# A change to a kernel

A Trainium2 kernel in raw Bass. Each change is traced through the code before it is run; then its result is given, and at the end why.

## The inputs

From the reference program:

~~~python
kernel_name = 'mk_macaron_d1_jaxref_r8_b58ce0'
_drawn_inputs = setup_inputs
def setup_inputs(seed: int=0):
    np.random.seed(seed)
    _w = jnp.asarray
    def _L0_attn_setup():
        import jax, jax.numpy as jnp
        import numpy as np
        D_MODEL, N_HEADS, N_KV, HEAD_DIM, D_LAT = (128, 8, 2, 128, 32)
        N_REP = N_HEADS // N_KV
        B, T = (2, 256)
        key = jax.random.key(seed)
        ks = jax.random.split(key, 8)
        s = lambda fan_in: 1.0 / np.sqrt(fan_in)
        return {'x': jax.random.normal(ks[0], (B, T, D_MODEL), jnp.float32), 'wq': jax.random.normal(ks[1], (D_MODEL, N_HEADS * HEAD_DIM), jnp.float32) * s(D_MODEL), 'wk_down': jax.random.normal(ks[2], (D_MODEL, N_KV * D_LAT), jnp.float32) * s(D_MODEL), 'wv_down': jax.random.normal(ks[3], (D_MODEL, N_KV * D_LAT), jnp.float32) * s(D_MODEL), 'wk_up': jax.random.normal(ks[4], (D_LAT, HEAD_DIM), jnp.float32) * s(D_LAT), 'wv_up': jax.random.normal(ks[5], (D_LAT, HEAD_DIM), jnp.float32) * s(D_LAT), 'wo': jax.random.normal(ks[6], (N_HEADS * HEAD_DIM, D_MODEL), jnp.float32) * s(N_HEADS * HEAD_DIM)}
    _L0_attn_in = _L0_attn_setup()
    def _L0_ffn_setup():
        import jax, jax.numpy as jnp
        import numpy as np
        TOP_K = 2
        EPS = 1e-10
        key = jax.random.key(seed)
        k1, k2, k3, k4 = jax.random.split(key, 4)
        B, S, H, E = (4, 256, 128, 8)
        tokens = jax.random.normal(k1, (B, S, H), dtype=jnp.float32)
        router_w = jax.random.normal(k2, (E, H), dtype=jnp.float32) * (1.0 / np.sqrt(H))
        router_b = jax.random.normal(k3, (E,), dtype=jnp.float32) * 0.01
        expert_weights = jax.random.normal(k4, (E, H, H), dtype=jnp.float32) * (1.0 / np.sqrt(H))
        return {'tokens': tokens, 'router_w': router_w, 'router_b': router_b, 'expert_weights': expert_weights}
    _L0_ffn_in = _L0_ffn_setup()
    _d = {'L0_attn_x': _L0_attn_in['x'], 'L0_attn_wq': _L0_attn_in['wq'], 'L0_attn_wk_down': _L0_attn_in['wk_down'], 'L0_attn_wv_down': _L0_attn_in['wv_down'], 'L0_attn_wk_up': _L0_attn_in['wk_up'], 'L0_attn_wv_up': _L0_attn_in['wv_up'], 'L0_attn_wo': _L0_attn_in['wo'], 'L0_ffn_router_w': _L0_ffn_in['router_w'], 'L0_ffn_router_b': _L0_ffn_in['router_b'], 'L0_ffn_expert_weights': _L0_ffn_in['expert_weights']}
    _x0 = _d['L0_attn_x']
    _d['L0_attn_x'] = jax.random.normal(jax.random.fold_in(jax.random.key(seed), 1), (4, 1024, 128), dtype=_x0.dtype)
    del _x0
    return _d
def setup_inputs(seed=0):
    import zlib
    import numpy as np
    out = dict(_drawn_inputs(seed))
    spreads = {}
    factors = {}
    for name, (base, spread) in spreads.items():
        noise = np.random.default_rng([zlib.crc32(name.encode()), seed]).standard_normal(out[name].shape)
        drawn = base * np.exp(spread * noise) if base else spread * noise
        out[name] = jnp.asarray(drawn.astype(out[name].dtype))
    for name, factor in factors.items():
        out[name] = (out[name] * factor).astype(out[name].dtype)
    return out
~~~

## The kernel

This version passes the check below. Parts that the changes do not touch are left out, as marked.

~~~python
from contextlib import ExitStack
import concourse.bass as bass
from concourse import mybir
F32 = mybir.dt.float32
F32R = mybir.dt.float32r
BF16 = mybir.dt.bfloat16
FP16 = mybir.dt.float16
ALU = mybir.AluOpType
ACT = mybir.ActivationFunctionType
AX = mybir.AxisListType
NB, T, D = 4, 1024, 128
P = 128
NT = T // P
CH = 512
NC = T // CH
TC = CH // P
NE = 8
NH, NKV, DL = 8, 2, 32
NR = NH // NKV
NU = NH * NC
SCALE = float(D) ** -0.5
LN_EPS = 1e-5
EPS = 1e-10
# ... lines 24 to 61 stand in the diff
    h, c = divmod(u, NC)
    return h * NBL + (TC - 1 if c == 0 else NBL - 1)
UNIT_ENDS = {last_block(u): u for u in range(NU)}
# ... lines 65 to 72 stand in the diff
def job_slot(j):
    return j * 3 // 2
JOB_AT = {job_slot(j): j for j in range(JOBS)}
ENTRIES = []
for _m in range(NS):
    if _m % NBL == MAX_LEAD - NBL - ROW_LEAD:
        ENTRIES.append(("row", _m // NBL - 1))
# ... lines 80 to 87 stand in the diff
    return not isinstance(b, int) or 0 <= b < NB
def need(engine, semaphore, value):
    if not isinstance(value, int) or value > 0:
        engine.wait_ge(semaphore, value)
# ... lines 92 to 112 left out
def macaron(nc, x, wq, wk_down, wv_down, wk_up, wv_up, wo, router_w, router_b, experts, out):
    ctx = ExitStack()
    with ctx:
        def sb(name, shape, dt=F32):
            return ctx.enter_context(nc.sbuf_tensor(name, shape, dt))
        def sem(name):
            return ctx.enter_context(nc.semaphore(name))
        def sems(name, n):
            return [sem(f"{name}{i}") for i in range(n)]
        bank = [ctx.enter_context(nc.psum_tensor(f"bank{i}", [P, CH], F32)) for i in range(8)]
# ... lines 123 to 127 left out
        half_power = sb("half_power", [P, NT])
# ... lines 129 to 140 left out
        down_hi = sb("down_hi", [P, 2 * NKV * DL], F32R)
        down_lo = sb("down_lo", [P, 2 * NKV * DL], F32R)
        we_hi = sb("we_hi", [P, NE * D], F32R)
        we_lo = sb("we_lo", [P, NE * D], F32R)
        rw_hi = sb("rw_hi", [P, NE], F32R)
        rw_lo = sb("rw_lo", [P, NE], F32R)
        wo_lat = sb("wo_lat", [P, NKV, D])
        x0 = sb("x0", [P, NT, D])
        x1 = sb("x1", [P, NT, D])
# ... lines 150 to 164 stand in the diff
        g_k = sb("g_k", [P, NT, NE])
# ... lines 166 to 173 stand in the diff
        k_lo = sb("k_lo", [NKV * DL, T], F32R)
# ... lines 175 to 191 stand in the diff
        const_step = sem("const_step")
        set_up = sem("set_up")
        prep_pe = sem("prep_pe")
# ... lines 195 to 197 left out
        bn_done = sems("bn_done", 3)
        stat_step = sems("stat_step", 3)
        rstd_step = sems("rstd_step", 3)
        xn_ready = sems("xn_ready", 3)
        xT_psum = sems("xT_psum", 3)
        xhi_ready = sems("xhi_ready", 3)
        xlo_ready = sems("xlo_ready", 3)
        logits_done = sems("logits_done", 2)
# ... lines 206 to 212 stand in the diff
        k_done = sem("k_done")
        v_done = sem("v_done")
        qhi_ready = sem("qhi_ready")
        qlo_ready = sem("qlo_ready")
# ... lines 217 to 223 stand in the diff
        m_merged = sem("m_merged")
        mT_psum = sem("mT_psum")
        mT_ready = sem("mT_ready")
        mlo_ready = sem("mlo_ready")
# ... lines 228 to 234 stand in the diff
        yT_ready = sem("yT_ready")
        attn_done = sem("attn_done")
        x2_ready = sem("x2_ready")
# ... lines 238 to 247 stand in the diff
            sp.dma_start(wk_up_sb[:], wk_up).then_inc(w_loaded, N_DMA)
            sp.dma_start(wv_up_sb[:], wv_up).then_inc(w_loaded, N_DMA)
            sp.dma_start(rw_sb[:], router_w).then_inc(w_loaded, N_DMA)
# ... lines 251 to 272 left out
            def slot(k, s):
# ... lines 274 to 281 left out
                if real(b):
                    if ls == STACK_1:
# ... lines 284 to 304 stand in the diff
        @block.gpsimd
        def _(pool):
            steps = [0]
            def step(ins):
                ins.then_inc(const_step, 1)
                steps[0] += 1
                pool.wait_ge(const_step, steps[0])
# ... lines 312 to 322 left out
            select(mask_kq[:], 0, [[1, P]], -1, ALU.is_ge, MASKED)
# ... lines 324 to 332 stand in the diff
                    h = ls // NBL
# ... lines 334 to 355 stand in the diff
            def copy(dst, src):
                return nc.scalar.activation(dst, src, ACT.Copy)
            act.wait_ge(w_loaded, 9 * N_DMA)
# ... lines 359 to 363 left out
            for n in range(2):
                act.wait_ge(prep_pe, 2 + n)
                copy(wqT[:, cols(n)], bank[1 + n][:]).then_inc(prep_act, 1)
            act.wait_ge(prep_pe, 4)
# ... lines 368 to 398 stand in the diff
            def slot(k, s):
                b, ls = at(k, s + ROW_LEAD)
# ... lines 401 to 407 left out
                if real(b):
# ... lines 409 to 411 left out
                    nc.scalar.activation(prob[:, ls % NP, 0:w], bank[ST + ls % NST][:, 0:w], ACT.Exp,
                                         scale=SCALE).then_inc(p_ready, 1)
            def front(b, s):
# ... lines 415 to 420 stand in the diff
                        need(act, stacked[h], b * N_DMA * (6 if h % NR == 0 else 3))
                    for c in range(NC):
                        act.wait_ge(k_done, b * NC + c + 1)
                        copy(k_hi[:, cols(c)], bank[FB + c][0:NKV * DL, :]).then_inc(khi_ready, 1)
                if 1 <= s - PROJ <= NKV * NC:
                    n = s - PROJ - 1
                    g, c = divmod(n, NC)
                    act.wait_ge(q_done, b * NKV * NC + n + 1)
# ... lines 429 to 435 stand in the diff
                if 0 <= n < NKV * NC:
                    g, c = divmod(n, NC)
                    act.wait_ge(yT_psum, b * NKV * NC + n + 1)
                    copy(yT[:, g, cols(c)], bank[FB + n % NFB][:]).then_inc(yT_ready, 1)
            def back(b, s):
# ... lines 441 to 446 stand in the diff
            V = nc.vector
# ... lines 448 to 457 stand in the diff
            dve.wait_ge(prep_act, 1)
            low(we_lo[:], we_sb[:], we_hi[:]).then_inc(prep_dve, 1)
            dve.wait_ge(prep_act, 2)
            low(down_lo[:], down_sb[:], down_hi[:]).then_inc(prep_dve, 1)
            dve.wait_ge(prep_act, 4)
            low(rw_lo[:], bank[0][:, 2 * DL:2 * DL + NE], rw_hi[:]).then_inc(prep_dve, 1)
# ... lines 464 to 475 stand in the diff
                        if n == 0:
                            dve.wait_ge(bn_done[l], (b + 1) * NT)
# ... lines 478 to 495 stand in the diff
                if n == 2:
# ... lines 497 to 504 stand in the diff
            logits = bank[FB][:, 0:NT * NE].rearrange("p (t e) -> p t e", t=NT)
            def routing(b, f, lo, hi):
                def step(n, op, *args, **kw):
                    if lo <= n < hi:
                        if n == 0:
                            dve.wait_ge(logits_done[f], b + 1)
                        else:
                            dve.wait_ge(gate_step[f], b * GATE_STEPS + n)
                        if n == 13:
                            dve.wait_ge(gate_exp[f], b + 1)
                        op(*args, **kw).then_inc(gate_step[f], 1)
# ... lines 516 to 538 left out
                step(20, V.reciprocal, r[6], r[6])
# ... lines 540 to 595 stand in the diff
                    u = UNIT_ENDS[ls]
# ... lines 597 to 609 stand in the diff
                if real(b) and ls % NBL == NBL - 1:
                    h = ls // NBL
                    dve.wait_ge(mx_red, b * NS + ls + 1)
# ... lines 613 to 615 left out
                if real(b):
                    h, (i, kc) = ls // NBL, MBLOCKS[ls % NBL]
                    w = min(CH, (i + 1) * P - kc * CH)
# ... lines 619 to 632 stand in the diff
            def front(b, s):
                if s == FRONT:
                    dve.wait_ge(x_loaded, (b + 1) * N_DMA)
# ... lines 636 to 642 stand in the diff
                        dve.wait_ge(khi_ready, b * NC + c + 1)
                        low(k_lo[:, cols(c)], bank[FB + c][0:NKV * DL, :], k_hi[:, cols(c)]).then_inc(klo_ready, 1)
                if 2 <= s - PROJ <= NKV * NC + 1:
                    n = s - PROJ - 2
                    g, c = divmod(n, NC)
# ... lines 648 to 654 stand in the diff
                    dve.wait_ge(attn_done, b * NC + c + 1)
                    if c == 0:
                        dve.wait_ge(kept, (b + 1) * N_DMA)
# ... lines 658 to 660 left out
            def back(b, s):
                if s == BACK:
                    dve.wait_ge(x2_ready, (b + 1) * NC)
# ... lines 664 to 670 stand in the diff
            mm = nc.tensor.matmul
# ... lines 672 to 686 left out
            for h in range(NH):
                g, r = divmod(h, NR)
                last = mm(bank[4][r * DL:(r + 1) * DL, g * D:(g + 1) * D], upT[:, DL:2 * DL], wo_sb[:, h, :],
                          start=True, stop=True)
# ... lines 691 to 708 stand in the diff
                last.then_inc(xT_psum[l], 1)
            def three(dst, lhs, rhs):
                mm(dst, lhs[0], rhs[0], start=True, stop=False)
                mm(dst, lhs[0], rhs[1], start=False, stop=False)
# ... lines 713 to 733 stand in the diff
                what, i = ENTRIES[(n - 2) % len(ENTRIES)]
# ... lines 735 to 740 left out
            def maximum(b, ls):
# ... lines 742 to 749 left out
                if diagonal:
                    last = mm(into[:, w - P:w], ident_b[:], mask_qk[:], start=False, stop=True)
                last.then_inc(mx_done, 1)
# ... lines 753 to 785 stand in the diff
                b, ls = at(k, s + ROW_LEAD)
# ... lines 787 to 802 left out
                for back_by in range(PV_LAG + PV_HOLD, PV_LAG - 1, -1):
                    b, ls = at(k, s - back_by)
# ... lines 805 to 825 stand in the diff
                    if n in (1, 2):
                        pe.wait_ge(klo_ready, b * NC + n)
# ... lines 828 to 844 stand in the diff
                        pe.wait_ge(yT_ready, b * NKV * NC + 1)
                    for i in range(TC):
                        last = nc.tensor.transpose(bank[FB + n % NFB][:, i * P:(i + 1) * P],
# ... lines 848 to 850 left out
                if n == NKV * NC:
                    pe.wait_ge(yT_ready, (b + 1) * NKV * NC)
                    for c in range(NC):
                        for i in range(TC):
                            t = c * TC + i
                            for g in range(NKV):
                                last = mm(bank[FB + c + 1][:, i * D:(i + 1) * D], yT[:, g, t * P:(t + 1) * P],
                                          wo_lat[:, g, :], start=g == 0, stop=g == NKV - 1)
                        last.then_inc(attn_done, 1)
            def back(b, s):
# ... lines 861 to 868 stand in the diff
def kernel(**inputs):
# ... lines 870 to 882 left out
~~~

## The check

Each version is built for the chip and then run in the instruction-level simulator with its race detector on. The run must end, and the outputs must be finite and agree with the reference within bounds. A version can fail by a data race, a semaphore race, a deadlock, NaN or inf, wrong values, a read of memory that it has not written, or a refusal by the build. The simulator fills memory that was never written with NaN and refuses most reads of bytes that still belong to an earlier tile. The race detector takes semaphore waits and drains, with what follows from them, as order. Queue order serves between TensorE's matmuls and transposes, except in the row-tile case below; on another engine it does not order a compute instruction's write after an earlier compute instruction's read, whatever the distance. It also counts as data races, when nothing orders them, two engines on one PSUM bank and 32-partition quadrant, reads included; two matmuls from different row tiles of one tiling mode into one bank and quadrant; and two Pool instructions in which different Q7 cores both read or both write the same 16 partitions, the cores being counted from each operand's start partition. A wait on an engine's compute instruction covers its earlier compute instructions. Most reads of SBUF or PSUM bytes last written under another tensor's name are refused, padding included.

## Change 1, to the kernel above

~~~diff
--- before.py
+++ after.py
@@ -24,38 +24,38 @@
 MASKED = -1e30
 MROW = 3 * DL
 KROWS = MROW + 2
-VCOLS = 3 * DL + 1
+VCOLS = DL + 1
 BLOCKS = [(c, j) for c in range(NC) for j in range(TC * (c + 1))]
 MBLOCKS = [(i, k) for i in range(NT) for k in range(i // TC + 1)]
 NBL = len(BLOCKS)
 NS = NH * NBL
 GS = NS // NKV
-MAX_LEAD = 22
-ROW_LEAD = 7
-PV_LAG = 4
+MAX_LEAD = 20
+ROW_LEAD = 6
+PV_LAG = 3
 PV_HOLD = 2
 NORM_LAG = PV_LAG + 1
 NP = 8
 NST = 2
 MX, ST, OB, FB = 0, 2, 4, 5
 NFB = 3
-CUT = 5
+CUT = 4
 JOIN = 5
 KEEP = 12
-FRONT = 11
-BACK = 62
-STACK_1, VPARTS_1 = 3, 3 + PV_LAG
-POWER, XN, XT, XLO = 4, 5, 6, 7
-LOGITS, ROUTE, Y, PICK = 9, 10, 11, 3
+FRONT = 5
+BACK = 39
+STACK_1, VALUES_1 = 3, 3 + PV_LAG
+POWER, XN, XT, XLO = 4, 6, 9, 10
+XT_STEP = 2
+LOGITS, ROUTE, PICK = 14, 16, 3
 ROUTE_SLOTS = 4
-LN1 = FRONT + Y + 28
-PROJ = LN1 + 9
+Y = [18, 34]
+LN1 = FRONT + Y[0] + 25
+PROJ = LN1 + XT + XT_STEP + 3
 STACK_0 = PROJ + 7
 STAT_STEPS = 7
 GATE_STEPS = 25
 N_DMA = 16
-TILE_STEPS = NE + 1
-COMB = NT * TILE_STEPS
 JOBS = 2 * NT
 CONST_STEPS = 9
 def last_block(u):
@@ -65,8 +65,9 @@
 def offset(s):
     c, j = BLOCKS[s % NBL]
     return max(0, j - TC * c) * P
-def on_pool(s):
-    return s % 24 != 23
+def diagonal(s):
+    c, j = BLOCKS[s % NBL]
+    return j >= TC * c
 def values_slot(s):
     n = BLOCKS[s % NBL][1]
     return s + max(0, PV_HOLD - n) + PV_LAG
@@ -80,8 +81,6 @@
     ENTRIES.append(("block", _m))
 ENTRY = {e: n for n, e in enumerate(ENTRIES)}
 assert len(ENTRIES) % 2 == 0
-def splits(s, pool):
-    return sum(on_pool(i) == pool for i in range(s + 1))
 def at(k, s):
     return k + s // NS if s // NS else k, s % NS
 def real(b):
@@ -150,15 +149,15 @@
         x1_kept = sb("x1_kept", [P, NT, D])
         x2 = sb("x2", [P, NT, D])
         x3 = sb("x3", [P, NT, D])
-        stats = sb("stats", [P, NT, 6])
-        neg_mean = sb("neg_mean", [P, NT])
-        diff = sb("diff", [P, NT])
-        var_eps = sb("var_eps", [P, NT])
-        rstd = sb("rstd", [P, NT])
-        shift = sb("shift", [P, NT])
+        stats = sb("stats", [P, 3, NT, 6])
+        neg_mean = sb("neg_mean", [P, 3, NT])
+        diff = sb("diff", [P, 3, NT])
+        var_eps = sb("var_eps", [P, 3, NT])
+        rstd = sb("rstd", [P, 3, NT])
+        shift = sb("shift", [P, 3, NT])
         xn = sb("xn", [P, NT, D])
-        xT_hi = sb("xT_hi", [P, T], F32R)
-        xT_lo = sb("xT_lo", [P, T], F32R)
+        xT_hi = sb("xT_hi", [P, 2, T], F32R)
+        xT_lo = sb("xT_lo", [P, 2, T], F32R)
         g_l = sb("g_l", [P, NT, NE])
         g_s = sb("g_s", [P, NT, NE])
         g_e = sb("g_e", [P, NT, NE])
@@ -166,8 +165,10 @@
         g_1 = sb("g_1", [P, NT, NE])
         g_2 = sb("g_2", [P, NT, NE])
         g_r = sb("g_r", [P, 8, NT])
-        gate = sb("gate", [P, NT, NE])
-        odd_sum = sb("odd_sum", [P, 2, D])
+        gate = sb("gate", [P, 2, NT, NE])
+        dve_sum = sb("dve_sum", [P, 2, 2, D])
+        scaled = sb("scaled", [P, 2, 2, 2, D])
+        pair_sum = sb("pair_sum", [P, 2, 2, D])
         q_hi = sb("q_hi", [P, NKV, T], F32R)
         q_lo = sb("q_lo", [P, NKV, T], F32R)
         k_hi = sb("k_hi", [NKV * DL, T], F32R)
@@ -175,17 +176,14 @@
         q_stack = sb("q_stack", [KROWS, NH, T], F32R)
         k_stack = sb("k_stack", [KROWS, NKV, T], F32R)
         v_lat = sb("v_lat", [P, NT, NKV, DL])
-        v_parts = sb("v_parts", [P, NT, NKV, VCOLS + 1], BF16)
-        v_rest = sb("v_rest", [P, NT, DL])
+        v_use = sb("v_use", [P, NT, NKV, VCOLS])
         m_part = sb("m_part", [P, NH, 2, NT])
         m_fin = sb("m_fin", [P, NH, NT])
         mT = sb("mT", [NT, NH, P])
         mT_hi = sb("mT_hi", [NT, NH, P], F32R)
         mT_lo = sb("mT_lo", [NT, NH, P], F32R)
         prob = sb("prob", [P, NP, CH])
-        prob_lo = sb("prob_lo", [P, NP, CH], FP16)
         rden = sb("rden", [P, 2, TC])
-        o_sum = sb("o_sum", [P, 2, TC, DL])
         y_lat = sb("y_lat", [P, NT, NH, DL])
         yT = sb("yT", [P, NKV, T])
         w_loaded = sem("w_loaded")
@@ -206,7 +204,10 @@
         gate_step = sems("gate_step", 2)
         gate_exp = sems("gate_exp", 2)
         y_done = sems("y_done", 2)
-        comb = sems("comb", 2)
+        dve_picked = sems("dve_picked", 2)
+        act_picked = sems("act_picked", 2)
+        pair_step = sems("pair_step", 2)
+        tile_done = sems("tile_done", 2)
         stored = sem("stored")
         kept = sem("kept")
         q_done = sem("q_done")
@@ -217,7 +218,7 @@
         khi_ready = sem("khi_ready")
         klo_ready = sem("klo_ready")
         v_ready = sem("v_ready")
-        v_step = sems("v_step", NKV)
+        v_placed = sems("v_placed", NKV)
         stacked = sems("stacked", NH)
         mx_done = sem("mx_done")
         mx_red = sem("mx_red")
@@ -228,7 +229,6 @@
         m_row = sems("m_row", 2)
         st_done = sem("st_done")
         p_ready = sem("p_ready")
-        split_done = {True: sem("split_pool"), False: sem("split_dve")}
         pv_done = sem("pv_done")
         norm_step = sem("norm_step")
         yT_psum = sem("yT_psum")
@@ -238,10 +238,12 @@
         CREDIT = 1
         def per_expert(ap):
             return ap.unsqueeze(2).to_broadcast([P, NT, NE])
-        def upper_half(s, w):
-            return prob[:, s % NP, :].bitcast(BF16)[:, 1:2 * w:2]
         def cols(c):
             return slice(c * CH, (c + 1) * CH)
+        def others_tiles(b, f):
+            if f == 0:
+                return (b - 2) * NT + CREDIT
+            return min(b + 3, NB) * NT if isinstance(b, int) else (b + 3) * NT
         block = ctx.enter_context(nc.Block())
         @block.sync
         def _(sp):
@@ -284,21 +286,23 @@
                         stack(b, 1)
                     if ls == KEEP:
                         need(sp, x2_ready, b * NC)
-                        sp.wait_ge(comb[0], (b + 1) * COMB)
+                        sp.wait_ge(tile_done[0], (b + 1) * NT)
                         sp.dma_start(x1_kept[:], x1[:]).then_inc(kept, N_DMA)
             def front(b, s):
                 if s == FRONT:
-                    need(sp, comb[0], b * COMB)
-                    sp.dma_start(x0[:], x[bass.ds(b, 1)].rearrange("o (t p) d -> p (o t) d", p=P))\
+                    tokens = x[bass.ds(b, 1)].rearrange("o (t p) d -> p (o t) d", p=P)
+                    need(sp, tile_done[0], b * NT)
+                    sp.dma_start(x0[:], tokens)\
                         .then_inc(x_loaded, N_DMA)
                 if s == STACK_0:
                     stack(b, 0)
             def join(b, s):
                 pass
             def back(b, s):
-                if s == BACK + Y + job_slot(JOBS - 1) + PICK + 2:
-                    sp.wait_ge(comb[1], (b + 1) * COMB + CREDIT)
-                    sp.dma_start(out[bass.ds(b, 1)].rearrange("o (t p) d -> p (o t) d", p=P), x3[:])\
+                if s == BACK + Y[1] + job_slot(JOBS - 1) + PICK + 1:
+                    tokens = out[bass.ds(b, 1)].rearrange("o (t p) d -> p (o t) d", p=P)
+                    sp.wait_ge(tile_done[1], (b + 1) * NT + CREDIT)
+                    sp.dma_start(tokens, x3[:])\
                         .then_inc(stored, N_DMA)
             timeline(sp, slot, front, join, back)
             sp.wait_ge(stored, NB * N_DMA + CREDIT)
@@ -324,9 +328,30 @@
             assert steps[0] == CONST_STEPS
             def norm_power(b, l):
                 pool.wait_ge(stat_step[l], (b + 1) * STAT_STEPS)
-                nc.gpsimd.tensor_tensor(rstd[:], var_eps[:], half_power[:], ALU.pow).then_inc(rstd_step[l], 1)
+                nc.gpsimd.tensor_tensor(rstd[:, l], var_eps[:, l], half_power[:], ALU.pow).then_inc(rstd_step[l], 1)
                 pool.wait_ge(rstd_step[l], b * 2 + 1)
-                nc.gpsimd.tensor_tensor(shift[:], neg_mean[:], rstd[:], ALU.mult).then_inc(rstd_step[l], 1)
+                nc.gpsimd.tensor_tensor(shift[:, l], neg_mean[:, l], rstd[:, l], ALU.mult).then_inc(rstd_step[l], 1)
+            def finish_tile(b, f, t, dst):
+                if t == 0:
+                    if f == 1:
+                        pool.wait_ge(stored, b * N_DMA + CREDIT)
+                    else:
+                        need(pool, kept, b * N_DMA)
+                both = pair_sum[:, t % 2]
+                step = b * 2 * NT + 2 * t
+                pool.wait_ge(act_picked[f], (b * JOBS + 2 * t + 2) * 2)
+                nc.gpsimd.tensor_tensor(both, scaled[:, t % 2, 0], scaled[:, t % 2, 1], ALU.add)\
+                    .then_inc(pair_step[f], 1)
+                pool.wait_ge(dve_picked[f], (b * JOBS + 2 * t + 2) * 2)
+                pool.wait_ge(pair_step[f], step + 1)
+                nc.gpsimd.tensor_tensor(both, both, dve_sum[:, t % 2], ALU.add).then_inc(pair_step[f], 1)
+                pool.wait_ge(pair_step[f], step + 2)
+                nc.gpsimd.tensor_tensor(dst[:, t, :], pair_sum[:, t % 2, 0], pair_sum[:, t % 2, 1], ALU.add)\
+                    .then_inc(tile_done[f], 1)
+            def expert_piece(b, f, n, dst):
+                j = JOB_AT.get(n - PICK)
+                if j is not None and j % 2:
+                    finish_tile(b, f, j // 2, dst)
             def slot(k, s):
                 b, ls = at(k, s + ROW_LEAD)
                 if ls % NBL == 0 and real(b):
@@ -334,22 +359,18 @@
                     pool.wait_ge(mT_ready, b * 2 * NH + 2 * h + 2)
                     nc.gpsimd.tensor_tensor(mT_lo[:, h, :], mT[:, h, :], mT_hi[:, h, :].bitcast(F32),
                                             ALU.subtract).then_inc(mlo_ready, 1)
-                b, ls = at(k, s)
-                if real(b) and on_pool(ls):
-                    w = CH - offset(ls)
-                    pool.wait_ge(p_ready, b * NS + ls + 1)
-                    nc.gpsimd.tensor_tensor(prob_lo[:, ls % NP, 0:w], prob[:, ls % NP, 0:w],
-                                            upper_half(ls, w), ALU.subtract).then_inc(split_done[True], 1)
             def front(b, s):
                 if s == FRONT + POWER:
                     norm_power(b, 0)
                 if s == LN1 + POWER:
                     norm_power(b, 1)
+                expert_piece(b, 0, s - FRONT - Y[0], x1)
             def join(b, s):
                 pass
             def back(b, s):
                 if s == BACK + POWER:
                     norm_power(b, 2)
+                expert_piece(b, 1, s - BACK - Y[1], x3)
             timeline(pool, slot, front, join, back)
         @block.scalar
         def _(act):
@@ -368,31 +389,52 @@
             copy(aq_hi[:], bank[3][:, 0:NH * DL]).then_inc(prep_act, 1)
             act.wait_ge(prep_pe, 5)
             copy(wo_lat[:].rearrange("p g n -> p (g n)"), bank[4][:, 0:NKV * D]).then_inc(prep_act, 1)
-            def normalise(b, l, src, c):
-                if c == 0:
+            def normalise(b, l, src, n):
+                if n == 0:
                     act.wait_ge(rstd_step[l], b * 2 + 2)
-                for t in range(c * TC, (c + 1) * TC):
-                    nc.scalar.activation(xn[:, t, :], src[:, t, :], ACT.Identity, bias=shift[:, t:t + 1],
-                                         scale=rstd[:, t:t + 1]).then_inc(xn_ready[l], 1)
+                    if l == 0:
+                        need(act, xT_psum[1], b * NC)
+                    elif l == 1:
+                        act.wait_ge(xT_psum[0], (b + 1) * NC)
+                        need(act, xT_psum[2], (b - 1) * NC)
+                    else:
+                        act.wait_ge(xT_psum[0], min(b + 3, NB) * NC if isinstance(b, int) else (b + 3) * NC)
+                        act.wait_ge(xT_psum[1], min(b + 2, NB) * NC if isinstance(b, int) else (b + 2) * NC)
+                for t in range(2 * n, 2 * n + 2):
+                    nc.scalar.activation(xn[:, t, :], src[:, t, :], ACT.Identity, bias=shift[:, l, t:t + 1],
+                                         scale=rstd[:, l, t:t + 1]).then_inc(xn_ready[l], 1)
             def high_part(b, l, c):
                 if c == 0:
                     if l == 0:
                         need(act, v_done, b)
-                        need(act, y_done[1], (b - 2) * JOBS + CREDIT)
                     elif l == 1:
                         act.wait_ge(y_done[0], (b + 1) * JOBS)
-                    elif isinstance(b, int):
-                        act.wait_ge(v_done, min(b + 3, NB))
+                    else:
                         act.wait_ge(y_done[1], b * JOBS + CREDIT)
-                    else:
-                        act.wait_ge(v_done, b + 3)
                 act.wait_ge(xT_psum[l], b * NC + c + 1)
-                copy(xT_hi[:, cols(c)], bank[FB + c][:]).then_inc(xhi_ready[l], 1)
+                copy(xT_hi[:, l // 2, cols(c)], bank[FB + c][:]).then_inc(xhi_ready[l], 1)
             def norm_piece(b, l, src, n):
-                if n in (XN, XN + 1):
+                if 0 <= n - XN < NT // 2:
                     normalise(b, l, src, n - XN)
-                if n in (XT, XT + 1):
-                    high_part(b, l, n - XT)
+                if n in (XT, XT + XT_STEP):
+                    high_part(b, l, (n - XT) // XT_STEP)
+            def expert_piece(b, f, n):
+                j = JOB_AT.get(n - PICK)
+                if j is None:
+                    return
+                t, half = divmod(j, 2)
+                if j == 0:
+                    act.wait_ge(gate_step[f], (b + 1) * GATE_STEPS)
+                    need(act, tile_done[1 - f], others_tiles(b, f))
+                if t < 2:
+                    need(act, tile_done[f], b * NT + f * CREDIT)
+                else:
+                    act.wait_ge(tile_done[f], b * NT + t - 1 + f * CREDIT)
+                act.wait_ge(y_done[f], b * JOBS + j + 1 + f * CREDIT)
+                for i in range(2):
+                    e = half * NE // 2 + 2 + i
+                    nc.scalar.activation(scaled[:, t % 2, half, i, :], bank[FB + j % NFB][:, (2 + i) * D:(3 + i) * D],
+                                         ACT.Copy, scale=gate[:, f, t, e:e + 1]).then_inc(act_picked[f], 1)
             def gate_exponent(b, f):
                 act.wait_ge(gate_step[f], b * GATE_STEPS + 3)
                 nc.scalar.activation(g_e[:], g_s[:], ACT.Exp).then_inc(gate_exp[f], 1)
@@ -415,6 +457,7 @@
                 norm_piece(b, 0, x0, s - FRONT)
                 if s == FRONT + ROUTE:
                     gate_exponent(b, 0)
+                expert_piece(b, 0, s - FRONT - Y[0])
                 norm_piece(b, 1, x1, s - LN1)
                 if s == PROJ:
                     for h in range(NH):
@@ -429,7 +472,7 @@
                     copy(q_hi[:, g, cols(c)], bank[FB + (n + 2) % NFB][:]).then_inc(qhi_ready, 1)
                 if s == PROJ + NKV * NC + 1:
                     act.wait_ge(v_done, b + 1)
-                    need(act, v_step[1], b * 4)
+                    need(act, v_placed[1], b)
                     copy(v_lat[:].rearrange("p t g l -> p (t g l)"), bank[FB][:]).then_inc(v_ready, 1)
             def join(b, s):
                 n = s - JOIN
@@ -441,6 +484,7 @@
                 norm_piece(b, 2, x2, s - BACK)
                 if s == BACK + ROUTE:
                     gate_exponent(b, 1)
+                expert_piece(b, 1, s - BACK - Y[1])
             timeline(act, slot, front, join, back)
         @block.vector
         def _(dve):
@@ -448,10 +492,10 @@
             for e in range(NE):
                 V.memset(rank[:, e:e + 1], float(NE - e)).then_inc(set_up, 1)
             V.memset(m_part[:], -3e38).then_inc(set_up, 1)
-            V.memset(v_parts[:, :, :, VCOLS - 1:VCOLS], 1.0).then_inc(set_up, 1)
+            V.memset(v_use[:, :, :, DL:VCOLS], 1.0).then_inc(set_up, 1)
             V.memset(k_stack[MROW:KROWS, :, :].bitcast(F32), -1.0).then_inc(set_up, 1)
             V.memset(g_r[:, 0, :], 0.0).then_inc(y_done[1], CREDIT)
-            V.memset(g_r[:, 1, :], 0.0).then_inc(comb[1], CREDIT)
+            V.memset(g_r[:, 1, :], 0.0).then_inc(tile_done[1], CREDIT)
             V.memset(g_r[:, 2, :], 0.0).then_inc(stored, CREDIT)
             def low(dst, src, hi):
                 return V.tensor_tensor(dst, src, hi.bitcast(F32), ALU.subtract)
@@ -464,12 +508,12 @@
             dve.wait_ge(prep_act, 7)
             low(aq_lo[:], bank[3][:, 0:NH * DL], aq_hi[:]).then_inc(prep_dve, 1)
             dve.wait_ge(set_up, NE + 3)
-            dve.wait_ge(comb[1], CREDIT)
+            dve.wait_ge(tile_done[1], CREDIT)
             dve.wait_ge(y_done[1], CREDIT)
             dve.wait_ge(stored, CREDIT)
             def halves(l, src, tiles):
                 for t in tiles:
-                    V.bn_stats(stats[:, t, :], src[:, t, :]).then_inc(bn_done[l], 1)
+                    V.bn_stats(stats[:, l, t, :], src[:, t, :]).then_inc(bn_done[l], 1)
             def statistics(b, l, lo, hi):
                 def step(n, op, *args, **kw):
                     if lo <= n < hi:
@@ -478,18 +522,18 @@
                         else:
                             dve.wait_ge(stat_step[l], b * STAT_STEPS + n)
                         op(*args, **kw).then_inc(stat_step[l], 1)
-                mean_e, sq_e, mean_o, sq_o = (stats[:, :, i] for i in (1, 2, 4, 5))
-                step(0, V.tensor_tensor, neg_mean[:], mean_e, mean_o, ALU.add)
-                step(1, V.tensor_tensor, diff[:], mean_e, mean_o, ALU.subtract)
-                step(2, V.tensor_tensor, diff[:], diff[:], diff[:], ALU.mult)
-                step(3, V.tensor_tensor, var_eps[:], sq_e, sq_o, ALU.add)
-                step(4, V.tensor_scalar, diff[:], diff[:], 0.25, LN_EPS, ALU.mult, ALU.add)
-                step(5, V.scalar_tensor_tensor, out=var_eps[:], in0=var_eps[:], scalar=1.0 / D, in1=diff[:],
+                mean_e, sq_e, mean_o, sq_o = (stats[:, l, :, i] for i in (1, 2, 4, 5))
+                step(0, V.tensor_tensor, neg_mean[:, l], mean_e, mean_o, ALU.add)
+                step(1, V.tensor_tensor, diff[:, l], mean_e, mean_o, ALU.subtract)
+                step(2, V.tensor_tensor, diff[:, l], diff[:, l], diff[:, l], ALU.mult)
+                step(3, V.tensor_tensor, var_eps[:, l], sq_e, sq_o, ALU.add)
+                step(4, V.tensor_scalar, diff[:, l], diff[:, l], 0.25, LN_EPS, ALU.mult, ALU.add)
+                step(5, V.scalar_tensor_tensor, out=var_eps[:, l], in0=var_eps[:, l], scalar=1.0 / D, in1=diff[:, l],
                      op0=ALU.mult, op1=ALU.add)
-                step(6, V.tensor_scalar, neg_mean[:], neg_mean[:], -0.5, None, ALU.mult)
+                step(6, V.tensor_scalar, neg_mean[:, l], neg_mean[:, l], -0.5, None, ALU.mult)
             def low_part(b, l, c):
                 dve.wait_ge(xhi_ready[l], b * NC + c + 1)
-                low(xT_lo[:, cols(c)], bank[FB + c][:], xT_hi[:, cols(c)]).then_inc(xlo_ready[l], 1)
+                low(xT_lo[:, l // 2, cols(c)], bank[FB + c][:], xT_hi[:, l // 2, cols(c)]).then_inc(xlo_ready[l], 1)
             def norm_piece(b, l, src, n):
                 if l != 1 and n in (0, 1):
                     halves(l, src, range(n * TC, (n + 1) * TC))
@@ -497,8 +541,8 @@
                     statistics(b, l, 0, 4)
                 if n == 3:
                     statistics(b, l, 4, STAT_STEPS)
-                if n in (XLO, XLO + 1):
-                    low_part(b, l, n - XLO)
+                if n in (XLO, XLO + XT_STEP):
+                    low_part(b, l, (n - XLO) // XT_STEP)
             r = [g_r[:, i, :] for i in range(8)]
             rank_b = rank[:].unsqueeze(1).to_broadcast([P, NT, NE])
             bias_b = rb_sb[:].unsqueeze(1).to_broadcast([P, NT, NE])
@@ -540,56 +584,36 @@
                 step(21, V.tensor_scalar, r[7], r[5], EPS, 1.0, ALU.mult, ALU.add)
                 step(22, V.tensor_tensor, r[7], r[7], r[6], ALU.mult)
                 step(23, V.tensor_tensor, r[7], r[7], r[4], ALU.mult)
-                step(24, V.tensor_tensor, gate[:], g_l[:], per_expert(r[7]), ALU.mult)
-            def combine(b, f, j, src, dst):
+                step(24, V.tensor_tensor, gate[:, f], g_l[:], per_expert(r[7]), ALU.mult)
+            def combine(b, f, j, src):
                 t, half = divmod(j, 2)
-                done = b * COMB + f * CREDIT + t * TILE_STEPS
                 if j == 0:
                     dve.wait_ge(gate_step[f], (b + 1) * GATE_STEPS)
-                    if f == 1:
-                        dve.wait_ge(stored, b * N_DMA + CREDIT)
+                    need(dve, tile_done[1 - f], others_tiles(b, f))
+                if t < 2:
+                    need(dve, tile_done[f], b * NT + f * CREDIT)
+                else:
+                    dve.wait_ge(tile_done[f], b * NT + t - 1 + f * CREDIT)
+                dve.wait_ge(y_done[f], b * JOBS + j + 1 + f * CREDIT)
+                for e in range(2):
+                    y = bank[FB + j % NFB][:, e * D:(e + 1) * D]
+                    w = gate[:, f, t, half * NE // 2 + e:half * NE // 2 + e + 1]
+                    acc = dve_sum[:, t % 2, e, :]
+                    if half:
+                        dve.wait_ge(dve_picked[f], (b * JOBS + j) * 2 - 1 + e)
+                    if half == 0 and e == 1:
+                        ins = V.tensor_scalar(acc, y, w, None, ALU.mult)
                     else:
-                        need(dve, kept, b * N_DMA)
-                dve.wait_ge(y_done[f], b * JOBS + j + 1 + f * CREDIT)
-                for e in range(NE // 2):
-                    ee = half * NE // 2 + e
-                    if ee >= 2:
-                        dve.wait_ge(comb[f], done + ee - 1)
-                    y = bank[FB + j % NFB][:, e * D:(e + 1) * D]
-                    w = gate[:, t, ee:ee + 1]
-                    odd = odd_sum[:, t % 2, :]
-                    if ee == 1:
-                        ins = V.tensor_scalar(odd, y, w, None, ALU.mult)
-                    else:
-                        acc = odd if ee % 2 else dst[:, t, :]
-                        ins = V.scalar_tensor_tensor(out=acc, in0=y, scalar=w, in1=acc if ee else src[:, t, :],
+                        ins = V.scalar_tensor_tensor(out=acc, in0=y, scalar=w, in1=acc if half else src[:, t, :],
                                                      op0=ALU.mult, op1=ALU.add)
-                    ins.then_inc(comb[f], 1)
-            def finish_tile(b, f, t, dst):
-                dve.wait_ge(comb[f], b * COMB + f * CREDIT + t * TILE_STEPS + NE)
-                V.tensor_tensor(dst[:, t, :], dst[:, t, :], odd_sum[:, t % 2, :], ALU.add).then_inc(comb[f], 1)
+                    ins.then_inc(dve_picked[f], 1)
             def expert_piece(b, f, n, src, dst):
                 if n - PICK in JOB_AT:
-                    combine(b, f, JOB_AT[n - PICK], src, dst)
-                j = JOB_AT.get(n - PICK - 1)
-                if j is not None and j % 2:
-                    finish_tile(b, f, j // 2, dst)
-                j = JOB_AT.get(n - PICK - 2)
+                    combine(b, f, JOB_AT[n - PICK], src)
+                j = JOB_AT.get(n - PICK - 3)
                 if j is not None and j % 2 and f == 0:
-                    dve.wait_ge(comb[0], b * COMB + (j // 2 + 1) * TILE_STEPS)
+                    dve.wait_ge(tile_done[0], b * NT + j // 2 + 1)
                     halves(1, dst, [j // 2])
-            def value_parts(b, g):
-                part = [v_parts[:, :, g, n * DL:(n + 1) * DL] for n in range(3)]
-                if g == 0:
-                    dve.wait_ge(v_ready, b + 1)
-                need(dve, pv_done, (b - 1) * NS + (g + 1) * GS)
-                V.tensor_copy(part[0], v_lat[:, :, g, :]).then_inc(v_step[g], 1)
-                dve.wait_ge(v_step[g], b * 4 + 1)
-                V.tensor_tensor(v_rest[:], v_lat[:, :, g, :], part[0], ALU.subtract).then_inc(v_step[g], 1)
-                dve.wait_ge(v_step[g], b * 4 + 2)
-                V.tensor_copy(part[1], v_rest[:]).then_inc(v_step[g], 1)
-                dve.wait_ge(v_step[g], b * 4 + 3)
-                V.tensor_tensor(part[2], v_rest[:], part[1], ALU.subtract).then_inc(v_step[g], 1)
             def slot(k, s):
                 b, ls = at(k, s - NORM_LAG)
                 if real(b) and ls in UNIT_ENDS:
@@ -597,13 +621,11 @@
                     h, c = divmod(u, NC)
                     dve.wait_ge(pv_done, b * NS + ls + 1)
                     o = bank[OB][:, 0:TC * VCOLS].rearrange("p (t v) -> p t v", t=TC)
-                    V.tensor_reduce(out=o_sum[:, u % 2], in_=o[:, :, 0:3 * DL].rearrange("p t (n l) -> p t l n", n=3),
-                                    op=ALU.add, axis=AX.X).then_inc(norm_step, 1)
-                    V.reciprocal(rden[:, u % 2, :], o[:, :, 3 * DL]).then_inc(norm_step, 1)
-                    dve.wait_ge(norm_step, b * 3 * NU + 3 * u + 2)
+                    V.reciprocal(rden[:, u % 2, :], o[:, :, DL]).then_inc(norm_step, 1)
+                    dve.wait_ge(norm_step, b * 2 * NU + 2 * u + 1)
                     if u == 0:
                         need(dve, yT_psum, b * NKV * NC)
-                    V.tensor_tensor(y_lat[:, c * TC:(c + 1) * TC, h, :], o_sum[:, u % 2],
+                    V.tensor_tensor(y_lat[:, c * TC:(c + 1) * TC, h, :], o[:, :, 0:DL],
                                     rden[:, u % 2, :].unsqueeze(2).to_broadcast([P, TC, DL]), ALU.mult)\
                         .then_inc(norm_step, 1)
                 b, ls = at(k, s + MAX_LEAD - 1)
@@ -619,14 +641,13 @@
                     dve.wait_ge(mx_done, b * NS + ls + 1)
                     V.reduce_max(m_part[:, h, kc, i:i + 1], bank[MX + ENTRY["block", ls] % 2][:, 0:w], AX.X).then_inc(mx_red, 1)
                 b, ls = at(k, s)
-                if real(b) and not on_pool(ls):
-                    w = CH - offset(ls)
-                    dve.wait_ge(p_ready, b * NS + ls + 1)
-                    V.tensor_tensor(prob_lo[:, ls % NP, 0:w], prob[:, ls % NP, 0:w], upper_half(ls, w),
-                                    ALU.subtract).then_inc(split_done[False], 1)
-                b, ls = at(k, s)
-                if real(b) and ls == VPARTS_1:
-                    value_parts(b, 1)
+                if real(b) and ls == VALUES_1:
+                    place_values(b, 1)
+            def place_values(b, g):
+                if g == 0:
+                    dve.wait_ge(v_ready, b + 1)
+                need(dve, pv_done, (b - 1) * NS + (g + 1) * GS)
+                V.tensor_copy(v_use[:, :, g, 0:DL], v_lat[:, :, g, :]).then_inc(v_placed[g], 1)
             def route_slice(b, f, n):
                 per = -(-GATE_STEPS // ROUTE_SLOTS)
                 routing(b, f, n * per, min(GATE_STEPS, (n + 1) * per))
@@ -636,7 +657,7 @@
                 norm_piece(b, 0, x0, s - FRONT)
                 if 0 <= s - FRONT - ROUTE < ROUTE_SLOTS:
                     route_slice(b, 0, s - FRONT - ROUTE)
-                expert_piece(b, 0, s - FRONT - Y, x0, x1)
+                expert_piece(b, 0, s - FRONT - Y[0], x0, x1)
                 norm_piece(b, 1, x1, s - LN1)
                 if s == PROJ + 1:
                     for c in range(NC):
@@ -648,7 +669,7 @@
                     dve.wait_ge(qhi_ready, b * NKV * NC + n + 1)
                     low(q_lo[:, g, cols(c)], bank[FB + (n + 2) % NFB][:], q_hi[:, g, cols(c)]).then_inc(qlo_ready, 1)
                 if s == STACK_0:
-                    value_parts(b, 0)
+                    place_values(b, 0)
             def join(b, s):
                 c = s - JOIN - NKV * NC - 1
                 if 0 <= c < NC:
@@ -664,7 +685,7 @@
                 norm_piece(b, 2, x2, s - BACK)
                 if 0 <= s - BACK - ROUTE < ROUTE_SLOTS:
                     route_slice(b, 1, s - BACK - ROUTE)
-                expert_piece(b, 1, s - BACK - Y, x2, x3)
+                expert_piece(b, 1, s - BACK - Y[1], x2, x3)
             timeline(dve, slot, front, join, back)
         @block.tensor
         def _(pe):
@@ -691,18 +712,19 @@
             last.then_inc(prep_pe, 1)
             pe.wait_ge(prep_act, 8)
             pe.wait_ge(prep_dve, 4)
+            def bank_freed(f, jobs):
+                need(pe, dve_picked[f], jobs * 2)
+                need(pe, act_picked[f], jobs * 2)
             def transposes(b, l, c):
                 if l == 0 and c == 0:
-                    need(pe, comb[1], (b - 2) * COMB + CREDIT)
                     need(pe, v_ready, b)
                     need(pe, qlo_ready, b * NKV * NC)
                     need(pe, x2_ready, (b - 1) * NC)
-                if l == 2 and c == 0 and isinstance(b, int):
-                    need(pe, comb[1], b * COMB + CREDIT)
+                if l == 1 and c == 0:
+                    need(pe, gate_step[1], (b - 2) * GATE_STEPS + 1)
+                if l == 2 and c == 0:
+                    bank_freed(0, (min(b + 3, NB) if isinstance(b, int) else b + 3) * JOBS)
                     pe.wait_ge(x2_ready, (b + 1) * NC)
-                if l == 2 and c == 0 and not isinstance(b, int):
-                    pe.wait_ge(v_ready, b + 3)
-                    pe.wait_ge(qlo_ready, (b + 3) * NKV * NC)
                 pe.wait_ge(xn_ready[l], b * NT + (c + 1) * TC)
                 for i in range(TC):
                     last = nc.tensor.transpose(bank[FB + c][:, i * P:(i + 1) * P], xn[:, c * TC + i, :], ident[:])
@@ -713,21 +735,24 @@
                 return mm(dst, lhs[1], rhs[0], start=False, stop=True)
             def both(hi, lo, *at):
                 return hi[at], lo[at]
-            def x_part(t):
-                return both(xT_hi, xT_lo, slice(None), slice(t * P, (t + 1) * P))
+            def x_part(f, t):
+                return both(xT_hi, xT_lo, slice(None), f, slice(t * P, (t + 1) * P))
             def router(b, f, l):
                 pe.wait_ge(xlo_ready[l], (b + 1) * NC)
                 for t in range(NT):
-                    last = three(bank[FB][:, t * NE:(t + 1) * NE], x_part(t), (rw_hi[:], rw_lo[:]))
+                    last = three(bank[FB][:, t * NE:(t + 1) * NE], x_part(f, t), (rw_hi[:], rw_lo[:]))
                 last.then_inc(logits_done[f], 1)
             def expert_products(b, f, j):
                 t, half = divmod(j, 2)
                 if j >= NFB:
-                    t0, half0 = divmod(j - NFB, 2)
-                    pe.wait_ge(comb[f], b * COMB + f * CREDIT + t0 * TILE_STEPS + (half0 + 1) * NE // 2)
+                    bank_freed(f, b * JOBS + j - NFB + 1)
                 elif j == 0:
                     pe.wait_ge(gate_step[f], b * GATE_STEPS + 1)
-                three(bank[FB + j % NFB][:], x_part(t), both(we_hi, we_lo, slice(None), cols(half)))\
+                    if f == 1:
+                        batches = min(b + 3, NB) if isinstance(b, int) else b + 3
+                        pe.wait_ge(v_ready, batches)
+                        pe.wait_ge(qlo_ready, batches * NKV * NC)
+                three(bank[FB + j % NFB][:], x_part(f, t), both(we_hi, we_lo, slice(None), cols(half)))\
                     .then_inc(y_done[f], 1)
             def bank_of(b, entry):
                 n = ENTRY[entry]
@@ -753,33 +778,26 @@
             def scores(b, ls):
                 h, (c, j) = ls // NBL, BLOCKS[ls % NBL]
                 off = offset(ls)
-                w = CH - off
-                diagonal = j >= TC * c
                 if ls % NBL == 0:
                     pe.wait_ge(m_row[h % 2], (b * NH // 2 + h // 2 + 1) * 2 * N_DMA)
                 need(pe, p_ready, b * NS + ls - NST + 1)
-                last = mm(bank[ST + ls % NST][:, 0:w], k_stack[:, h // NR, j * P:(j + 1) * P],
-                          q_stack[:, h, c * CH + off:(c + 1) * CH], start=True, stop=not diagonal)
-                if diagonal:
+                last = mm(bank[ST + ls % NST][:, 0:CH - off], k_stack[:, h // NR, j * P:(j + 1) * P],
+                          q_stack[:, h, c * CH + off:(c + 1) * CH], start=True, stop=not diagonal(ls))
+                if diagonal(ls):
                     last = mm(bank[ST + ls % NST][:, 0:P], ident_b[:], mask_kq[:], start=False, stop=True)
                 last.then_inc(st_done, 1)
             def values(b, ls):
                 h, (c, j) = ls // NBL, BLOCKS[ls % NBL]
                 off = offset(ls)
-                w = CH - off
                 first, final = j == 0, ls in UNIT_ENDS
                 if ls % GS == 0:
-                    pe.wait_ge(v_step[ls // GS], (b + 1) * 4)
-                mine = on_pool(ls)
-                pe.wait_ge(split_done[mine], b * splits(NS - 1, mine) + splits(ls, mine))
+                    pe.wait_ge(v_placed[ls // GS], b + 1)
+                pe.wait_ge(p_ready, b * NS + ls + 1)
                 if first:
-                    need(pe, norm_step, (b * NU + h * NC + c) * 3)
-                v = v_parts[:, j, h // NR, 0:VCOLS]
-                hi = upper_half(ls, w)
+                    need(pe, norm_step, (b * NU + h * NC + c) * 2)
                 for n, i in enumerate(range(off // P, TC)):
-                    acc = bank[OB][:, i * VCOLS:(i + 1) * VCOLS]
-                    mm(acc, hi[:, n * P:(n + 1) * P], v, start=first and i == 0, stop=False, skip_group_check=True)
-                    last = mm(acc, prob_lo[:, ls % NP, n * P:(n + 1) * P], v, start=False,
+                    last = mm(bank[OB][:, i * VCOLS:(i + 1) * VCOLS], prob[:, ls % NP, n * P:(n + 1) * P],
+                              v_use[:, j, h // NR, :], start=first and i == 0,
                               stop=final and i == TC - 1, skip_group_check=True)
                 last.then_inc(pv_done, 1)
             def slot(k, s):
@@ -805,21 +823,21 @@
                     if real(b) and values_slot(ls) == ls + back_by:
                         values(b, ls)
             def norm_piece(b, l, n):
-                if n in (XT, XT + 1):
-                    transposes(b, l, n - XT)
+                if n in (XT, XT + XT_STEP):
+                    transposes(b, l, (n - XT) // XT_STEP)
             def front(b, s):
                 norm_piece(b, 0, s - FRONT)
                 if s == FRONT + LOGITS:
                     router(b, 0, 0)
-                if s - FRONT - Y in JOB_AT:
-                    expert_products(b, 0, JOB_AT[s - FRONT - Y])
+                if s - FRONT - Y[0] in JOB_AT:
+                    expert_products(b, 0, JOB_AT[s - FRONT - Y[0]])
                 norm_piece(b, 1, s - LN1)
                 nk = NKV * DL
                 if s == PROJ:
                     pe.wait_ge(xlo_ready[1], (b + 1) * NC)
                     for c in range(NC):
                         three(bank[FB + c][0:nk, :], (down_hi[:, 0:nk], down_lo[:, 0:nk]),
-                              both(xT_hi, xT_lo, slice(None), cols(c))).then_inc(k_done, 1)
+                              both(xT_hi, xT_lo, slice(None), 0, cols(c))).then_inc(k_done, 1)
                 if 1 <= s - PROJ <= NKV * NC:
                     n = s - PROJ - 1
                     g, c = divmod(n, NC)
@@ -828,17 +846,19 @@
                     elif n == 3:
                         pe.wait_ge(qlo_ready, b * NKV * NC + 1)
                     three(bank[FB + (n + 2) % NFB][:], both(aq_hi, aq_lo, slice(None), slice(g * P, (g + 1) * P)),
-                          both(xT_hi, xT_lo, slice(None), cols(c))).then_inc(q_done, 1)
+                          both(xT_hi, xT_lo, slice(None), 0, cols(c))).then_inc(q_done, 1)
                 if s == PROJ + NKV * NC + 1:
                     pe.wait_ge(qlo_ready, b * NKV * NC + 2)
                     for t in range(NT):
-                        last = three(bank[FB][:, t * nk:(t + 1) * nk], x_part(t), (down_hi[:, nk:], down_lo[:, nk:]))
+                        last = three(bank[FB][:, t * nk:(t + 1) * nk], x_part(0, t), (down_hi[:, nk:], down_lo[:, nk:]))
                     last.then_inc(v_done, 1)
             def join(b, s):
                 n = s - JOIN
                 if n == 0:
-                    pe.wait_ge(norm_step, (b + 1) * NU * 3)
-                    need(pe, comb[1], b * COMB + CREDIT)
+                    pe.wait_ge(norm_step, (b + 1) * NU * 2)
+                    need(pe, tile_done[1], b * NT + CREDIT)
+                    pe.wait_ge(v_ready, min(b + 2, NB) if isinstance(b, int) else b + 2)
+                    pe.wait_ge(qlo_ready, (min(b + 2, NB) if isinstance(b, int) else b + 2) * NKV * NC)
                 if 0 <= n < NKV * NC:
                     g, c = divmod(n, NC)
                     if n == NFB:
@@ -861,8 +881,8 @@
                 norm_piece(b, 2, s - BACK)
                 if s == BACK + LOGITS:
                     router(b, 1, 2)
-                if s - BACK - Y in JOB_AT:
-                    expert_products(b, 1, JOB_AT[s - BACK - Y])
+                if s - BACK - Y[1] in JOB_AT:
+                    expert_products(b, 1, JOB_AT[s - BACK - Y[1]])
             timeline(pe, slot, front, join, back)
 _INS = ["L0_attn_x", "L0_attn_wq", "L0_attn_wk_down", "L0_attn_wv_down", "L0_attn_wk_up", "L0_attn_wv_up",
         "L0_attn_wo", "L0_ffn_router_w", "L0_ffn_router_b", "L0_ffn_expert_weights"]
~~~

### Trace

1. Diff inventory, in order.
- Constants: VCOLS 97 to 33, MAX_LEAD 20, ROW_LEAD 6, PV_LAG 3, FRONT 5, BACK 39, XN 6, XT 9, XLO 10, XT_STEP 2, ROUTE 16, Y [18, 34], LN1, PROJ.
- Helpers: `diagonal` added; `on_pool` and `splits` removed.
- Buffers: `stats` to `shift` per norm; `xT_hi`/`xT_lo` and `gate` per FFN; `dve_sum`, `scaled`, `pair_sum`, `v_use` added; `v_parts`, `prob_lo`, `o_sum` removed.
- Semaphores: `dve_picked`, `act_picked`, `pair_step`, `tile_done`, `v_placed` added; `comb`, `v_step`, `split_done` removed.
- SP: waits move to `tile_done`.
- Pool: `finish_tile` added, split work removed.
- ACT: new norm waits, and `expert_piece` reading banks 5..7.
- DVE: `combine` takes two experts per half, tile statistics move, `place_values` added, normalisation takes two ops.
- PE: `bank_freed`, new waits in transposes, experts and join, and one fp32 product per tile of a value block.

2. Constants by hand. NBL = 4 + 8 = 12, NS = 96, JOBS = 16. `job_slot(15)` = 45 // 2 = 22. FRONT + Y[0] = 23, LN1 = 5 + 18 + 25 = 48, PROJ = 48 + 9 + 2 + 3 = 62, BACK + Y[1] = 73. The store falls at 73 + 22 + 3 + 1 = 99. The old one fell at 62 + 11 + 22 + 3 + 2 = 100, also past 96, so the timeline already carries such slots over. Its lines are left out.

3. Values path. `v_use` gets its ones column from the memset at `DL:VCOLS`, and columns 0..31 from `place_values` before `v_placed[g]`. PE waits `v_placed[ls // GS] >= b + 1`. The overwrite waits `pv_done` at (b-1)*NS + (g+1)*GS, the group's last read. `v_lat` is overwritten only after `v_placed[1] >= b`, a later DVE instruction than group 0's copy. Four accumulators of 33 columns fill 132 of 512. One start at j = 0, i = 0 clears the bank's bits, so the other accumulators overwrite on first touch. Both operands are fp32 in SBUF. Closed.

4. Normalisation. `V.reciprocal` is the first of two `norm_step` increments per unit; the multiply waits `b * 2 * NU + 2 * u + 1`. PE's next unit waits `(b * NU + h * NC + c) * 2`, so bank 4 is not rewritten early. Can `rden[:, u % 2]` be overwritten while read? Unit u follows `pv_done`, whose PE block waited for unit u-1's multiply; that covers u-2. The multiply has one PSUM tensor, which is legal.

5. Pool sums. For t = 0 the pool waits `act_picked` at (b*16 + 2)*2, which is 4 for b = 0: two jobs, two increments each. `dve_picked` has the same count. Reuse of `scaled[:, t % 2]` and `dve_sum[:, t % 2]` at t = 2 waits `tile_done` = b*8 + 1, tile 0. At t = 7 it waits b*8 + 6, tile 5. The two FFNs share the buffers, and `need(..., tile_done[1 - f], others_tiles(b, f))` separates them. In `combine` half 1, (bJ + j)*2 - 1 + e names exactly the half-0 result being accumulated. The SBUF traffic holds.

6. Expert banks in PSUM. PE writes job j as one 512-column bank: `three(bank[FB + j % NFB][:], ...)`, then increments `y_done[f]`. DVE does `dve.wait_ge(y_done[f], b * JOBS + j + 1 + f * CREDIT)` and reads `bank[FB + j % NFB][:, e * D:(e + 1) * D]` for e = 0, 1. ACT does `act.wait_ge(y_done[f], ...)` with the same value and reads `bank[FB + j % NFB][:, (2 + i) * D:(3 + i) * D]`. Do the disjoint columns matter? For b = 0, f = 0, j = 0 both engines wait `y_done[0] >= 1` and both touch bank 5, all 128 partitions: DVE columns 0..255, ACT columns 256..511. The Trainium skill's PSUM page says that ScalarE and VectorE on one bank and quadrant at once collide, reads against reads and disjoint columns included.

7. Could another wait order that pair? ACT's other waits are `gate_step[0] >= 25`, `tile_done[1]` (skipped, since -16 + 1 is negative) and `tile_done[0]` (skipped at 0). DVE's are the same set. Neither waits for the other's pick of job j. `tile_done[f]` reaches back only to tile t-2: at j = 7 (t = 3, bank 6) it is b*8 + 2, tiles 0 and 1. At j = 15 (bank 5) it is tile 5. `bank_freed` orders PE's rewrite after both readers, but not the readers between themselves. The old version had DVE alone reading these banks, under `comb`. The pair is unordered for all 16 jobs, each FFN and each batch.

8. LN1 statistics. `halves(1, dst, [j // 2])` now runs when `n - PICK - 3` is a job slot. Tile 7 needs n = 22 + 6 = 28, slot 23 + 28 = 51. `if n == 2:` followed by `statistics(b, l, 0, 4)` falls at slot LN1 + 2 = 50, and its first step waits `bn_done[l] >= (b + 1) * NT`. Does another engine raise `bn_done[1]`? Only the DVE's `bn_stats` does. Tile 6 (job 13, slot 19) adds the seventh at n = 25, slot 48. With slots issued in ascending order, the DVE at slot 50 waits for 8, holds 7, and the eighth lies behind the wait in its own queue. Formerly the margin was n = 27 against n = 30. This is a hang, met after the reads of step 6: job 0 is picked at slot 26.

9. Remaining places. `gate[:, 0]` is rewritten after the DVE has waited `tile_done[0]` for tile 7 of the previous batch; `gate[:, 1]` after `attn_done`, which follows PE's `tile_done[1]` wait in join. LN1's transposes at slot 57 reuse bank 5 after the back router's logits; `need(pe, gate_step[1], (b - 2) * GATE_STEPS + 1)` awaits routing step 0, though the routing steps that might read logits later are left out. Join's `v_ready` at b + 2 names the batch projected one period earlier, so it is reachable. The first Pool increment of `tile_done[1]` follows its wait on `stored`, whose credit the DVE issues after the `tile_done[1]` credit.

10. Weighing. Two faults stand. ACT and DVE read bank 5 together from the first expert job of batch 0 with nothing ordering them, on every schedule. The DVE's self-wait at slot 50 comes later in the same batch. The expected first failure is therefore the PSUM bank conflict, reported as a data race; the hang is the alternative if the run's stop is reported ahead of it.

Verdict before the run: it fails with a data race (chance of passing: 2 in 100).

### Result

The version failed with a data race.

~~~text
PsumBankConflict: PSUM bank conflict (core 0): DVE READ(bank5) and the earlier Activation READ(bank5) both use PSUM bank 5, partitions 0-31, and nothing orders them: the earlier instruction is Activation instruction #20 and engine DVE is only synchronized with Activation instructions through #19.
Prior Instruction I-981 : ACT Activation wait:S[y_done0]>=1 out=[dt.float32@scaled_set:[[1024, 128], [1, 128]]] in=[dt.float32@bank5_set+256:[[512, 128], [1, 128]], 0, dt.float32@gate_set+2:[[128, 128], [1, 1]], 0] func=ActivationFunctionType.Copy  update:S[act_picked0]++1
Current Instruction I-3026 : DVE TensorScalarPtr wait:S[y_done0]>=1 out=[dt.float32@dve_sum_set:[[512, 128], [1, 128]]] in=[dt.float32@bank5_set:[[512, 128], [1, 128]], dt.float32@gate_set:[[128, 128], [1, 1]], dt.float32@x0_set:[[1024, 128], [1, 128]]] op0=AluOpType.mult reverse0=False op1=AluOpType.add reverse1=False apply_transpose=False is_tensor_scalar_addr=False is_scalar_tensor_tensor=True is_tensor_tensor_scan=False negate_second_output=False  update:S[dve_picked0]++1
~~~

## Trying a fix

Steps 6 and 7 found this: Activation I-981 reads bank5+256 and DVE I-3026 reads bank5, both behind y_done0>=1 only. ACT must await both DVE picks of its job. Step 8's queue hang, 51 behind 50, needs the tile statistics one slot earlier.

~~~diff
--- before.py
+++ after.py
@@ -432,4 +432,5 @@
                     act.wait_ge(tile_done[f], b * NT + t - 1 + f * CREDIT)
                 act.wait_ge(y_done[f], b * JOBS + j + 1 + f * CREDIT)
+                act.wait_ge(dve_picked[f], (b * JOBS + j + 1) * 2)
                 for i in range(2):
                     e = half * NE // 2 + 2 + i
@@ -611,5 +612,5 @@
                 if n - PICK in JOB_AT:
                     combine(b, f, JOB_AT[n - PICK], src)
-                j = JOB_AT.get(n - PICK - 3)
+                j = JOB_AT.get(n - PICK - 2)
                 if j is not None and j % 2 and f == 0:
                     dve.wait_ge(tile_done[0], b * NT + j // 2 + 1)
~~~

ACT reads job j only after both DVE picks of it, and `bank_freed` still holds PE for both, so reuse is ordered. DVE's pick waits only for earlier tiles, so no cycle is seen. Tile 7's `bn_stats` moves to slot 50, where `expert_piece` precedes `norm_piece`, so the count reaches 8 before the wait. The left-out lines and numeric agreement remain the risk, smaller than the evidence for both cures. Chance of passing: 86 in 100.

The patched version passed the check.

The run confirms that the patched version passes in the simulator; it was not run on a chip. The new ACT wait cures the conflict, giving up the overlap of both engines on one job. No run had the ACT wait together with `n - PICK - 3`, so step 8's hang is unproven. "ACT must await both DVE picks" is too strong: the rule asks only that the two reads be ordered, in either direction. "DVE's pick waits only for earlier tiles" is false: it also awaits `y_done[f]`, at job 0 `gate_step[f]`. So is "behind y_done0>=1 only": both engines awaited `gate_step[f]` too.

## Why change 1 failed

The deciding rule is in the Trainium skill's PSUM page and in the message: two engines may not use one bank and quadrant at once, two reads at disjoint columns included. Before the change DVE was the one reader of the expert products in these banks, so no second engine's read of the expert products had to be kept apart from its own. A chip is at risk too: the page reports error 1004 and wrong data when such reads overlap.

The trace in hindsight. The forecast before the run of change 1 was right, and steps 6 and 7 decided it. Step 7's "DVE alone reading these banks" is true of the expert products only: the old ACT also read banks 5 and 6 in `copy(xT_hi[:, cols(c)], bank[FB + c][:])`, and `xhi_ready` kept the DVE's read of the same bank behind it.

Step 8's hang was not run by itself. Its recount holds: job 15 at 22 gives n = 28, slot 51, against `statistics` at slot 50. It assumes that the left-out timeline issues slots in ascending order. In the patched version `n - PICK - 2` gives n = 27, slot 50, where `expert_piece` stands before `norm_piece(b, 1, x1, s - LN1)`, and that version runs to its end.

Step 9 on join's `v_ready` and on routing's later reads of the logits rests on left-out lines. The failing result settles neither; the patch does not touch those waits, and the patched version passes with them.

To carry over. When work on a PSUM bank is split between ScalarE and VectorE, check that waits, direct or through another engine, order the two engines' accesses to one bank and quadrant: disjoint columns and a shared producer semaphore do not keep them apart there.
